# A change to a kernel

A Trainium2 kernel in raw Bass. Each change is traced through the code before it is run; then its result is given, and at the end why.

## The inputs

From the reference program:

~~~python
kernel_name = 'mk_flamingo_gated_d1_seqx_r4_baa6c3'
~~~

The reference program's inputs, by name, type and shape:

~~~text
x: float32 [64, 128, 256]
ctx_1024: float32 [64, 128, 256]
mask_BxS2_bf0: bool [64, 128]
g_xattn: float32 [1]
g_ffn: float32 [1]
L0_xattn_Wq: float32 [256, 1024]
L0_xattn_Wk: float32 [256, 1024]
L0_xattn_Wv: float32 [256, 1024]
L0_xattn_Wo: float32 [1024, 256]
L0_xattn_bo: float32 [256]
L0_ffn_w_gate: float32 [768, 256]
L0_ffn_w_up: float32 [768, 256]
L0_ffn_w_down: float32 [256, 768]
~~~

## The kernel

This version passes the check below. Parts that the changes do not touch are left out, as marked.

~~~python
from contextlib import ExitStack
import concourse.bass as bass
from concourse import mybir
ALU = mybir.AluOpType
ACT = mybir.ActivationFunctionType
F32 = mybir.dt.float32
F32R = mybir.dt.float32r
I16 = mybir.dt.int16
U16 = mybir.dt.uint16
U8 = mybir.dt.uint8
X = mybir.AxisListType.X
P = 128
NB = 4
HD = 64
# ... lines 15 to 24 left out
def wait(eng, s, n):
    if not isinstance(n, int) or n > 0:
        eng.wait_ge(s, n)
class Handover:
    def __init__(self, nc, st, G, D, KC, IC):
        def sb(name, shape, dt=F32):
            return st.enter_context(nc.sbuf_tensor(name, shape, dt, side="right"))
        def sem(name):
            return st.enter_context(nc.semaphore(name))
# ... lines 34 to 37 left out
        self.banks = [st.enter_context(nc.psum_tensor(n, [P, NB * P], F32)) for n in ("trans", "pv")]
# ... lines 39 to 42 left out
def attention(nc, x, ctx, mask, g_xattn, wq, wk, wv, wo, bo, w_ffn, ident, ones, x1_d, xn2_d, w_raw, amax_x, wd, hand):
    B, S, D = x.shape
    INNER = wq.shape[1]
    assert S == P and D == 2 * P and INNER % P == 0 and B % NB == 0
    KC = D // P
    NC = INNER // P
    G = B // NB
    U = G * NC
    T = NB * P
    VH = 512
# ... lines 53 to 80 stand in the diff
        def sem(name):
            return st.enter_context(nc.semaphore(name))
        w_hi = [sb(f"w{n}_hi", [P, KC * INNER], F32R) for n in "qkvo"]
# ... lines 84 to 92 left out
        v_sb = sb("v_sb", [P, NB, INNER])
        masked = sb("masked", [P, 2, NB, P])
        prob = sb("prob", [P, 2, 2, NB, P])
        probT = sb("probT", [P, 2, NB, P])
        neg_max = sb("neg_max", [P, 2, NB])
        psums = sb("psums", [P, 2, NB])
        rsums = sb("rsums", [P, 2, NB])
# ... lines 100 to 104 left out
        x1, xn2, x1_stored, xn2_stored = hand.x1, hand.xn2, hand.x1_stored, hand.xn2_stored
# ... lines 106 to 113 left out
        m_sum, m_dif, v_sum, m_sq, v_eps = (sb(n, [P, NB]) for n in ("m_sum", "m_dif", "v_sum", "m_sq", "v_eps"))
        rstd = sb("rstd", [P, NB])
        rstd2 = sb("rstd2", [P, NB])
# ... lines 117 to 122 stand in the diff
        w_loaded = [sem(f"w_loaded{i}") for i in range(len(PIECES))]
        w_high = sem("w_high")
        w_ready = sem("w_ready")
# ... lines 126 to 139 left out
        projected = [sem(f"projected{b}") for b in range(2)]
        copied = [sem(f"copied{b}") for b in range(2)]
        high_done = sem("high_done")
        scored = sem("scored")
        masked_done = sem("masked_done")
        max_done = sem("max_done")
        exp_done = sem("exp_done")
# ... lines 147 to 153 stand in the diff
        x1_ready = sem("x1_ready")
        wo_done = sem("wo_done")
        stats2_done = sem("stats2_done")
# ... lines 157 to 164 left out
        ffn_copied = sem("ffn_copied")
# ... lines 166 to 173 left out
        def wait_x1(eng, g):
            if isinstance(g, int) and g == 0:
                return
            eng.wait_ge(x1_ready, 2 * g)
        def drive(eng, step):
            for c in range(NC):
                step(0, c)
            with eng.Fori(1, G - 1) as i:
                for c in range(NC):
                    step(i, c)
            for c in range(NC):
# ... lines 185 to 195 stand in the diff
        def parts(g, c):
            u = g * NC + c
            if not isinstance(g, int):
                return u, True, True, True, True
            return u, u < U, 0 < u <= U, 2 <= u < U + 2, g < G - 1
        def w_stage(n):
            if n == 2:
                return v_sb[:, 2:2 + KC, :]
            a = w_raw[:, (n % 2) * KC * INNER:(n % 2 + 1) * KC * INNER] if n < 2 else w_raw[:, 0:KC * INNER]
            return a.rearrange("p (k n) -> p k n", k=KC if n < 2 else 1)
# ... lines 206 to 211 stand in the diff
        block = st.enter_context(nc.Block())
        @block.sync
        def _(sp):
# ... lines 215 to 218 left out
            def load_mask(g):
                rows = mask[bass.ds(g * NB, NB)].rearrange("(o b) k -> o b k", o=1)
                sp.dma_start(mask_u8[:], rows.broadcast_to([P, NB, P])).then_inc(mask_loaded, 16)
            def load_w(i):
                n, lo, hi = PIECES[i]
                if n < 3:
                    src = (wq, wk, wv)[n].rearrange("(c p) n -> p c n", p=P)[:, :, lo:hi]
                    to = staged(i)
                else:
                    src = wo.rearrange("(c p) n -> p c n", p=P)
                    to = w_raw[:, 0:KC * INNER].rearrange("p (c n) -> p c n", n=wo.shape[1])
                sp.dma_start(to, src).then_inc(w_loaded[i], 16)
# ... lines 231 to 241 left out
            sp.wait_ge(w_ready, 4)
# ... lines 243 to 248 left out
            def load_next(g):
                sp.wait_ge(mask_ready, g + 1)
                sp.wait_ge(projected[1], nth(g, 1)[1])
# ... lines 252 to 256 left out
            sp.wait_ge(w_ready, len(PIECES))
# ... lines 258 to 265 left out
            for b in range(2):
                sp.wait_ge(xn2_stored, 16 * (b + 1))
                sp.dma_start(hand.xin[:, b], xn2_d[:, b]).then_inc(hand.x_loaded[b], 16)
            store(G - 1)
        @block.gpsimd
        def _(gp):
            gp.memset(ident[:], 0.0).then_inc(ident_zero, 1)
# ... lines 273 to 278 left out
            for low in range(2):
                rows = slice(low * HALF, (low + 1) * HALF)
# ... lines 281 to 293 left out
            def step(g, c):
                u, new, soft, old, more = parts(g, c)
                if soft:
                    for h in range(2):
                        gp.wait_ge(recip_done, 2 * (u - 1) + h + 1)
                        pr = prob[:, (c + 1) % 2, h]
                        gp.tensor_tensor(pr, pr, rsums[:, h, :].rearrange("p (b o) -> p b o", o=1).broadcast_to([P, NB, P]),
                                         ALU.mult).then_inc(normed, 1)
# ... lines 302 to 306 left out
                if c == YC + 1 and new and not (isinstance(g, int) and g == 0):
                    make_rstd2(g - 1)
                if c == 5 and new and more:
# ... lines 310 to 315 left out
            for h in range(2):
                gp.wait_ge(recip_done, 2 * (U - 1) + h + 1)
                pr = prob[:, (NC - 1) % 2, h]
                gp.tensor_tensor(pr, pr, rsums[:, h, :].rearrange("p (b o) -> p b o", o=1).broadcast_to([P, NB, P]),
                                 ALU.mult).then_inc(normed, 1)
            make_rstd2(G - 1)
        @block.scalar
        def _(act):
            def w_high_part(i):
                act.wait_ge(w_loaded[i], 16)
                nc.scalar.activation(w_part(w_hi, i), staged(i), ACT.Copy).then_inc(w_high, 1)
            def high(g, i, n):
                b, before = nth(g, i)
# ... lines 329 to 347 stand in the diff
                    act.wait_ge(projected[b], before + 1)
                    wait(act, scored, 2 * u)
                    nc.scalar.activation(qT[:], proj[b][:], ACT.Copy, scale=SCALE).then_inc(copied[b], 1)
                nxt = c == NC - 1 and new and more
                ts = jobs_of(c, "t")
                if nxt:
                    for i, n in ts[:KC]:
# ... lines 355 to 360 stand in the diff
                    act.wait_ge(projected[b], before + 1)
                    wait(act, scored, 2 * u)
# ... lines 363 to 371 stand in the diff
                    wait(act, wo_done, u - 2)
                    nc.scalar.activation(o_hi[:], pv[:], ACT.Copy).then_inc(out_high, 1)
                if isinstance(g, int) and g == 0 and c < 3:
# ... lines 375 to 379 left out
            w_high_part(2)
            w_high_part(3)
# ... lines 382 to 407 stand in the diff
            def w_low_part(i):
                dve.wait_ge(w_high, i + 1)
                nc.vector.tensor_tensor(w_part(w_lo, i), staged(i), w_part(w_hi, i).bitcast(F32), ALU.subtract).then_inc(w_ready, 1)
# ... lines 411 to 435 left out
            def low(g, i, n, high_before):
                b, before = nth(g, i)
                dve.wait_ge(high_done, high_before + 1)
                nc.vector.tensor_tensor(t_lo[n // KC][:, n % KC, :], proj[b][:], t_hi[n // KC][:, n % KC, :].bitcast(F32),
                                        ALU.subtract).then_inc(copied[b], 1)
            def step(g, c):
                u, new, soft, old, more = parts(g, c)
                nxt = c == NC - 1 and new and more
                if soft:
                    for h in range(2):
                        n = 2 * (u - 1) + h + 1
                        dve.wait_ge(scored, n)
                        wait(dve, exp_done, NB * (n - 2))
                        nc.vector.tensor_tensor(masked[:, h], score[h][:], mask_add[:], ALU.add).then_inc(masked_done, 1)
                        dve.wait_ge(masked_done, n)
                        nc.vector.tensor_reduce(neg_max[:, h, :], masked[:, h], X, ALU.max, negate=True).then_inc(max_done, 1)
                        if nxt:
                            low(g, *jobs_of(c, "t")[h], 2 * KC * (g + 1) + h)
                if c == 0 and new:
                    dve.wait_ge(mask_loaded, 16 * (g + 1))
                    if isinstance(g, int) and g == 0:
                        dve.wait_ge(consts, 4)
                    for e in range(2):
                        last = nc.vector.scalar_tensor_tensor(mask_add[:, e::2], mask_u8[:, e::2], -FMAX,
                                                              causal[:, e:e + 1].broadcast_to([P, NB // 2, P]),
# ... lines 461 to 470 stand in the diff
                    nc.vector.reciprocal(rsums[:, 0, :], psums[:, 0, :]).then_inc(recip_done, 1)
                if new:
                    for i, n in jobs_of(c, "v"):
                        b, before = nth(g, i)
# ... lines 475 to 480 stand in the diff
                    layernorm_moments(g + 1)
                if c == 6 and new and more:
# ... lines 483 to 492 stand in the diff
                    dve.wait_ge(out_high, u - 1)
                    wait(dve, wo_done, u - 2)
                    nc.vector.tensor_tensor(o_lo[:], hand.banks[1][:], o_hi[:].bitcast(F32), ALU.subtract).then_inc(out_split, 1)
                if isinstance(g, int):
                    for work, n in beside.get((g, c), []):
                        work(n)
                if c == YC and new and not (isinstance(g, int) and g == 0):
                    second_stats(g - 1)
                if c == 4 and new and more:
                    layernorm_stats(g + 1)
                if c == YC + 3 and new and not (isinstance(g, int) and g == 0):
                    second_norm(g - 1)
                if c == NC - 1 and new and more and not (isinstance(g, int) and g == 0):
# ... lines 506 to 511 left out
            def weight_scales(n):
# ... lines 513 to 518 left out
                nc.vector.reciprocal(w_inv[:], w_scale[:]).then_inc(dequantised, 1)
# ... lines 520 to 535 left out
            def residual(g):
                dve.wait_ge(xres_ready, g)
                wait(dve, x1_stored, 16 * (g - 1))
                dve.wait_ge(wo_done, NC * g)
                for n in range(2):
                    rows = slice(n * NB // 2, (n + 1) * NB // 2)
                    nc.vector.scalar_tensor_tensor(x1[:, rows], y[:, rows], tg[:, 0:1],
                                                   xres[:, rows], ALU.mult, ALU.add).then_inc(x1_ready, 1)
# ... lines 544 to 560 left out
            for h in range(2):
                nc.vector.memset(score[h][:], 0.0).then_inc(score_zero, 1)
            w_low_part(0)
            normalise(0)
            w_low_part(1)
            for n in range(2 * KC):
                low(-1, first_job(n), n, n)
# ... lines 568 to 577 stand in the diff
                nc.vector.reciprocal(rsums[:, h, :], psums[:, h, :]).then_inc(recip_done, 1)
            def ffn_low_part(n):
                dve.wait_ge(ffn_high, n + 1)
                to, bank = ffn_weights(n, 1)
                nc.vector.tensor_tensor(to, bank, ffn_weights(n, 0)[0].bitcast(F32), ALU.subtract).then_inc(ffn_copied, 1)
            for h in range(2):
                n = 2 * (U - 1) + h + 1
                dve.wait_ge(scored, n)
                dve.wait_ge(exp_done, NB * (n - 2))
# ... lines 587 to 601 stand in the diff
            dve.wait_ge(xres_ready, G)
            dve.wait_ge(x1_stored, 16 * (G - 1))
            for n in range(2):
                rows = slice(n * NB // 2, (n + 1) * NB // 2)
                dve.wait_ge(half_out, n + 1)
                nc.vector.scalar_tensor_tensor(x1[:, rows], y[:, rows], tg[:, 0:1],
                                               xres[:, rows], ALU.mult, ALU.add).then_inc(x1_ready, 1)
            second_stats(G - 1)
            second_max(G - 2).then_inc(max_taken, 1)
# ... lines 611 to 617 stand in the diff
            pe.wait_ge(consts, 1)
            def product(b, before, stat, mov, n=KC):
                wait(pe, copied[b], before)
                passes = [(k, s, m) for k in range(n) for s, m in split(0, 1)]
                for j, (k, s, m) in enumerate(passes):
                    last = nc.tensor.matmul(proj[b][:], stat(s, k), mov(m, k), start=(j == 0), stop=(j == len(passes) - 1))
                last.then_inc(projected[b], 1)
            def weights_left(g, c, i, n):
                b, before = nth(g, i)
                w, t = (w_hi[n], w_lo[n]), (t_hi[n], t_lo[n])
                product(b, before, lambda s, k: w[s][:, k * INNER + c * P:k * INNER + (c + 1) * P], lambda m, k: t[m][:, k, :])
            def value(g, i, n):
                b, before = nth(g, i)
                e, half = n % NB, n // NB
                t, w = (t_hi[1], t_lo[1]), (w_hi[2], w_lo[2])
                product(b, before, lambda s, k: t[s][:, k, e * P:(e + 1) * P],
                        lambda m, k: w[m][:, k * INNER + half * VH:k * INNER + (half + 1) * VH])
            def transpose_in(g, i, n):
                b, before = nth(g, i)
                if n == 0:
                    pe.wait_ge(xn_ready, g + 2)
                if n == KC:
                    pe.wait_ge(ctx_loaded, 16 * (g + 2))
                wait(pe, copied[b], before)
                src = (xn, ctx_in)[n // KC]
# ... lines 643 to 654 stand in the diff
                    b, before = nth(g, i)
# ... lines 656 to 664 stand in the diff
                        scores_free(*then)
                    for h in range(2):
                        last = nc.tensor.matmul(pv[h * HD:(h + 1) * HD, b, :], v_sb[:, b, c * P + h * HD:c * P + (h + 1) * HD],
                                                probT[:, h, b, :], start=True, stop=True)
                last.then_inc(pv_done, 1)
            def scores(g, c, u):
                rows = [slice(h * HD, (h + 1) * HD) for h in range(2)]
                if isinstance(u, int) and u == 0:
                    pe.wait_ge(score_zero, 2)
                for b in range(NB):
                    late = 1 - b % 2
                    for half in (late, 1 - late):
                        keys = P if half == late else HALF
                        at = b * P + half * HALF
                        for h in range(2):
                            last = nc.tensor.matmul(score[h][half * HALF:(half + 1) * HALF, b, 0:keys], qT[rows[h], at:at + HALF],
                                                    kT[rows[h], b * P:b * P + keys], start=True, stop=True)
                            if b == NB - 1 and half != late:
                                last.then_inc(scored, 1)
            def out_product(u, c, o=(o_hi, o_lo), end=False):
                pe.wait_ge(out_split, u + 1)
                w = (w_hi[3], w_lo[3])
                for e in range(NB):
                    if end and e == NB // 2:
                        last.then_inc(half_out, 1)
                    for j, (s, m) in enumerate(split(0, 1)):
                        last = nc.tensor.matmul(y[:, e, :], o[s][:, e * P:(e + 1) * P], w[m][:, c * D:(c + 1) * D],
                                                start=(c == 0 and j == 0 and e % 2 == 0), stop=(c == NC - 1 and j == 2), skip_group_check=True)
                last.then_inc(half_out if end else wo_done, 1)
            def step(g, c):
                u, new, soft, old, more = parts(g, c)
                co = (c - 2) % NC
                nxt = c == NC - 1 and new and more
# ... lines 698 to 714 stand in the diff
                        wait_x1(pe, g)
# ... lines 716 to 740 stand in the diff
                    scores(g, c, u)
            for n in range(11 * NB):
                nc.tensor.transpose(trans[:, n % NB, :], ident[:], ident[:])
            for n in range(2 * KC):
                transpose_in(-1, first_job(n), n)
# ... lines 746 to 756 stand in the diff
                        at = W1 + (h * HI + e) * D + k * P
                    else:
# ... lines 759 to 786 stand in the diff
    with eng.Fori(1, G // 2 - 1) as i:
        step(2 * i, 0, False)
        step(2 * i + 1, 1, False)
    step(G - 2, 0, False)
    step(G - 1, 1, True)
def product(nc, bank, stat, mov, KC):
    passes = [(k, s, m) for k in range(KC) for s, m in split(0, 1)]
    for j, (k, s, m) in enumerate(passes):
        last = nc.tensor.matmul(bank, stat(s, k), mov(m, k), start=(j == 0), stop=(j == len(passes) - 1))
    return last
def gate_products(nc, w_raw, ident, ones, xn2_d, n_x_d, gate_d, wup, n_x, xT, stage, amax_x, ext_gate, s_x, G, hand):
    I, KC = wup[0].shape[2], wup[0].shape[1]
    D = KC * P
    IC, T = I // P, NB * P
    RING = IC
    W1 = IC * D
    with ExitStack() as st:
        def sb(name, shape, dt=F32):
            return st.enter_context(nc.sbuf_tensor(name, shape, dt))
        def sem(name):
            return st.enter_context(nc.semaphore(name))
        wgate, xin, x_loaded, x_transposed = hand.wgate, hand.xin, hand.x_loaded, hand.x_transposed
# ... lines 809 to 839 left out
        def _(sp):
# ... lines 841 to 853 left out
            sp.wait_ge(hand.x1_stored, 16 * G)
            sp.wait_ge(hand.xn2_stored, 16 * G)
# ... lines 856 to 864 left out
        def _(act):
            for n in range(len(w_jobs)):
                act.wait_ge(w_transposed, n + 1)
                to, bank = weights(n, 0)
                nc.scalar.activation(to, bank, ACT.Copy).then_inc(w_high, 1)
            def quantise_x(t):
                wait(act, x_split, 2 * t)
                for k in range(KC):
                    act.wait_ge(x_transposed, KC * t + k + 1)
                    nc.scalar.activation(n_full[:, k, :], tr[k][:], ACT.Copy, scale=inv_x[:, 0:1]).then_inc(x_int, 1)
            def widen_x(t, b, part):
                wait(act, product_done, IC * (t - 1))
                act.wait_ge(x_split, 2 * t + part + 1)
                nc.scalar.activation(xT[b][part][:], n_x[:, b, part], ACT.Copy).then_inc(x_ready, 1)
            def step(t, b, last):
                if not last:
                    quantise_x(t + 1)
                for n in range(IC):
# ... lines 883 to 886 left out
                    nc.scalar.activation(stage[b][:, n * T:(n + 1) * T], ring[n][:], ACT.Copy).then_inc(staged, 1)
# ... lines 888 to 891 left out
            for k in range(KC):
                for part in range(2):
# ... lines 894 to 897 left out
                    nc.scalar.activation(xT[0][part][:, k, :], n_x[:, 0, part, k, :], ACT.Copy).then_inc(first_ready if k < KC - 1 else x_ready, 1)
            two_buffers(act, G, step)
        @block.vector
        def _(dve):
# ... lines 902 to 908 left out
            v.reciprocal(inv_x[:], s_x[:]).then_inc(scale_step, 1)
            dve.wait_ge(scale_step, 2)
            def low_part(n):
                dve.wait_ge(w_high, n + 1)
                to, bank = weights(n, 1)
                v.tensor_tensor(to, bank, weights(n, 0)[0].bitcast(F32), ALU.subtract).then_inc(w_copied, 1)
# ... lines 915 to 939 left out
        def _(pe):
            for n, (k, h) in enumerate(w_jobs):
                if n == 0:
                    pe.wait_ge(amax_local, 1)
                    nc.tensor.transpose(ring[0][0:1, 0:P], a1[:], ident[:]).then_inc(amax_row, 1)
# ... lines 945 to 958 left out
            def step(t, b, last):
                first = isinstance(t, int) and t == 0
# ... lines 961 to 989 left out
def gate_scales(nc, ident, ones, gate_d, last_gate, ext_gate, s_x, s_g, k_g, k_p, s_p, G, N):
    with ExitStack() as st:
        def sb(name, shape, dt=F32):
            return st.enter_context(nc.sbuf_tensor(name, shape, dt))
        def sem(name):
            return st.enter_context(nc.semaphore(name))
# ... lines 996 to 999 left out
        rows = st.enter_context(nc.psum_tensor("rows_g", [P, P], F32))
# ... lines 1001 to 1019 left out
        with ExitStack() as st1:
            block = st1.enter_context(nc.Block())
            @block.tensor
            def _(pe):
                pe.wait_ge(local, 2)
                nc.tensor.transpose(rows[0:2, :], a1[:], ident[:]).then_inc(row_done, 1)
# ... lines 1026 to 1028 left out
            def _(act):
# ... lines 1030 to 1032 left out
            def _(dve):
# ... lines 1034 to 1042 left out
                v.tensor_reduce(tops[:], rows[0:2, :], X, ALU.max).then_inc(top_done, 1)
                dve.wait_ge(top_done, 1)
                v.tensor_scalar(spread[:], ident[0:2, 0:2], tops[:, 0:1], None, ALU.mult).then_inc(spread_done, 1)
# ... lines 1046 to 1059 left out
        with ExitStack() as st2:
# ... lines 1061 to 1068 left out
            loaded, rounded, sig_done, sig_int, prod_done, reduced, am_local, am_row, am_topped, am_all = (
                st2.enter_context(nc.semaphore(n)) for n in
# ... lines 1071 to 1075 left out
            def _(sp):
# ... lines 1077 to 1084 left out
            def _(pe):
                pe.wait_ge(slow_known, 1)
                with if_slow(pe):
                    pe.wait_ge(am_local, 1)
                    nc.tensor.transpose(rows[0:1, :], am1[:], ident[:]).then_inc(am_row, 1)
# ... lines 1090 to 1092 left out
            def _(act):
                act.wait_ge(slow_known, 1)
                with if_slow(act):
                    with act.Fori(0, G) as t:
                        act.wait_ge(loaded, 16 * t + 16)
                        nc.scalar.activation(n_g[:], gate[:], ACT.Copy, scale=k_g[:, 0:1]).then_inc(rounded, 1)
# ... lines 1099 to 1101 left out
            def _(dve):
                v = nc.vector
                dve.wait_ge(slow_known, 1)
                with if_slow(dve):
# ... lines 1106 to 1116 left out
                    v.tensor_reduce(am_top[:], rows[0:1, :], X, ALU.max).then_inc(am_topped, 1)
# ... lines 1118 to 1132 left out
    KC, T = wup[0].shape[1], NB * P
    for e in range(2):
        n = 2 * i + e
        last = product(nc, pair[:, e * T:(e + 1) * T], lambda s, k: wup[s][:, k, n * P:(n + 1) * P],
                       lambda m, k: xT[m][:, k, :], KC)
# ... lines 1138 to 1150 left out
def up_products(nc, n_x_d, gate_d, up_d, wup, n_x, xT, gate, sig, n_s, stage, n_p, ahead, amax_up, s_g, k_g, k_p, G, IC):
    T = NB * P
    KC = wup[0].shape[1]
# ... lines 1154 to 1156 left out
    with ExitStack() as st:
        def sb(name, shape, dt=F32):
            return st.enter_context(nc.sbuf_tensor(name, shape, dt))
        def sem(name):
            return st.enter_context(nc.semaphore(name))
# ... lines 1162 to 1183 left out
        def before(t, r, q):
# ... lines 1185 to 1188 left out
        def _(sp):
# ... lines 1190 to 1214 left out
        def _(act):
            def round_gate(t, h):
                wait(act, gate_loaded[h], 16 * t)
                wait(act, silu_int[h], t)
                nc.scalar.activation(n_g[:, h], gate[:, h], ACT.Copy, scale=k_g[:, 0:1]).then_inc(rounded[h], 1)
# ... lines 1220 to 1227 left out
            def keep(t, r, q, i):
# ... lines 1229 to 1233 left out
                to = stage[1 if isinstance(t, int) and t == G - 1 else 0]
                nc.scalar.activation(to[:, i * PN:(i + 1) * PN], pair[((r * PAIRS + i) % RING)][:], ACT.Copy).then_inc(staged, 1)
            def step(t, r, q):
                first = isinstance(t, int) and t == 0
# ... lines 1238 to 1251 left out
        def _(dve):
# ... lines 1253 to 1273 left out
        def _(gp):
# ... lines 1275 to 1286 left out
        def _(pe):
# ... lines 1288 to 1301 left out
def hidden_max(nc, ident, ones, n_x_d, n_u_d, up_d, wup, n_x, xT, up, n_u, hid, n_p, ahead, prefetch, amax_up, amax_hid, s_x, s_p, s_hid, G, N):
    KC, T = wup[0].shape[1], NB * P
# ... lines 1304 to 1314 left out
    def step_of(p):
        kind, n = order[p]
# ... lines 1317 to 1322 left out
    with ExitStack() as st:
        def sb(name, shape, dt=F32):
            return st.enter_context(nc.sbuf_tensor(name, shape, dt))
        def sem(name):
            return st.enter_context(nc.semaphore(name))
# ... lines 1328 to 1348 left out
        def _(sp):
# ... lines 1350 to 1367 left out
        def _(act):
# ... lines 1369 to 1390 left out
        def _(gp):
# ... lines 1392 to 1397 left out
        def _(dve):
# ... lines 1399 to 1439 left out
        def _(pe):
# ... lines 1441 to 1464 left out
def down_products(nc, loads, g_ffn, ident, ones, n_h, n_low, res, n_p, wd, out, amax_hid, s_hid, G, IC):
    D = wd[0].shape[1] // IC
    KC, T = D // P, NB * P
# ... lines 1468 to 1470 left out
    with ExitStack() as st:
        def sb(name, shape, dt=F32):
            return st.enter_context(nc.sbuf_tensor(name, shape, dt))
        def sem(name):
            return st.enter_context(nc.semaphore(name))
# ... lines 1476 to 1507 left out
        def _(sp):
# ... lines 1509 to 1531 left out
        def _(act):
# ... lines 1533 to 1555 left out
        def _(dve):
# ... lines 1557 to 1578 left out
            def result(t, b):
# ... lines 1580 to 1582 left out
                for h in range(2):
                    rows = slice(h * NB // 2, (h + 1) * NB // 2)
# ... lines 1585 to 1616 left out
        def _(pe):
# ... lines 1618 to 1646 left out
def program(nc, x, ctx, mask, g_xattn, g_ffn, wq, wk, wv, wo, bo, w_gate, w_up, w_down, out):
    B, S, D = x.shape
    I = w_up.shape[0]
    G, IC, KC, T = B // NB, I // P, D // P, NB * P
# ... lines 1651 to 1653 left out
        return nc.dram_tensor(name, shape, dt, kind="Internal").ap()
# ... lines 1655 to 1660 left out
    with ExitStack() as st:
        def sb(name, shape, dt=F32):
            return st.enter_context(nc.sbuf_tensor(name, shape, dt))
# ... lines 1664 to 1668 left out
        ident = sb("ident", [P, P])
# ... lines 1670 to 1673 left out
        hand = Handover(nc, before_n_p, G, D, KC, IC)
# ... lines 1675 to 1677 left out
        with ExitStack() as st1:
            def sb1(name, shape, dt=F32, side="left"):
                return st1.enter_context(nc.sbuf_tensor(name, shape, dt, side=side))
# ... lines 1681 to 1729 left out
~~~

## The check

Each version is built for the chip and then run in the instruction-level simulator with its race detector on. The run must end, and the outputs must be finite and agree with the reference within bounds. A version can fail by a data race, a semaphore race, a deadlock, NaN or inf, wrong values, a read of memory that it has not written, or a refusal by the build. The simulator fills memory that was never written with NaN and refuses most reads of bytes that still belong to an earlier tile.

## Change 1, to the kernel above

~~~diff
--- before.py
+++ after.py
@@ -53,28 +53,35 @@
     HALF = P // 2
     assert NC == 8 and INNER == 2 * VH
     YC = 3
+    V_JOBS = [(0,), (1, 2), (3,), (4,), (5,), (6,), (7,), ()]
     jobs = []
     for c in range(NC):
-        jobs += [(c, "q", 0)]
+        jobs += [(c, "turn", 0), (c, "q", 0)]
         if c == NC - 1:
             jobs += [(c, "t", n) for n in range(KC)]
-        jobs += [(c, "k", 0)]
-        if c < 2:
-            jobs += [(c, "v", 2 * c), (c, "v", 2 * c + 1)]
-        elif c < 6:
-            jobs += [(c, "v", NB + c - 2)]
+        jobs += [(c, "v", n) for n in V_JOBS[c]] + [(c, "k", 0)]
     jobs += [(NC - 1, "t", n) for n in range(KC, 2 * KC)]
     NJ = len(jobs)
     FIRST = 2 * KC
-    last_k = jobs.index((NC - 1, "k", 0))
     assert NJ % 2 == 0 and FIRST % 2 == 0
     def first_job(n):
         return NJ - FIRST + n
     def jobs_of(c, kind):
         return [(i, n) for i, (cc, k, n) in enumerate(jobs) if cc == c and k == kind]
+    no_turn = [jobs.index((c, "turn", 0)) for c in range(2)]
+    no_input = [i for i, (_, kind, _) in enumerate(jobs) if kind == "t"]
     def nth(g, i):
-        skipped = KC // 2 if isinstance(g, int) and g == G - 1 and i == last_k else 0
-        return i % 2, (FIRST + i) // 2 + (NJ // 2) * g - skipped
+        left_out = [a for a in no_turn if not isinstance(g, int) or g > 0 or g == 0 and a < i]
+        if isinstance(g, int) and g >= G - 1:
+            left_out += [a for a in no_input if g == G or a < i]
+        return i % 2, (FIRST + i) // 2 + (NJ // 2) * g - sum(a % 2 == i % 2 for a in left_out)
+    def turn_job(u):
+        if not isinstance(u, int):
+            return None
+        if u >= U:
+            b, before = nth(G, 0)
+            return b, before + u - U
+        return nth(u // NC, jobs_of(u % NC, "turn")[0][0])
     with ExitStack() as st:
         def sb(name, shape, dt=F32):
             return st.enter_context(nc.sbuf_tensor(name, shape, dt))
@@ -117,6 +124,8 @@
         mhalf = sb("mhalf", [P, NB])
         proj = [st.enter_context(nc.psum_tensor(f"proj{b}", [P, T], F32)) for b in range(2)]
         score = [st.enter_context(nc.psum_tensor(f"score{h}", [P, NB, P], F32)) for h in range(2)]
+        def halves(a):
+            return a[:].rearrange("p (h b q) -> p h b q", h=2, b=NB)
         trans, pv = (a[:].rearrange("p (b q) -> p b q", b=NB) for a in hand.banks)
         y = st.enter_context(nc.psum_tensor("y", [P, NB, D], F32))
         PIECES = [(0, 0, P), (1, 0, P), (2, 0, VH), (0, P, INNER), (1, P, INNER), (2, VH, INNER), (3, 0, KC * INNER)]
@@ -147,7 +156,7 @@
         recip_done = sem("recip_done")
         normed = sem("normed")
         transposed = sem("transposed")
-        probT_copied = [sem(f"probT_copied{h}") for h in range(2)]
+        first_copied = sem("first_copied")
         pv_done = sem("pv_done")
         out_high = sem("out_high")
         out_split = sem("out_split")
@@ -185,11 +194,11 @@
                 step(G - 1, c)
         HI = W1 // (KC * P) // 2
         ffn_jobs = [("gate", k, h) for k in range(KC) for h in range(2)] + [("down", i, 0) for i in range(HI)]
-        ffn_banks = [proj[0][:], proj[1][:]] + [a[:].rearrange("p b q -> p (b q)") for a in score]
+        ffn_banks = [proj[1][:]] + [a[:].rearrange("p b q -> p (b q)") for a in score]
         last_hi, last_lo = t_hi[0][:, 0, :], t_lo[0][:, 0, :]
         def ffn_weights(n, part):
             kind, k, h = ffn_jobs[n]
-            bank = ffn_banks[n % 4]
+            bank = ffn_banks[n % 3]
             if kind == "gate":
                 return hand.wgate[part][:, k, h * HI * P:(h + 1) * HI * P], bank[:, 0:HI * P]
             return wd[part][:, 2 * k * D:(2 * k + 2) * D], bank
@@ -206,6 +215,8 @@
         def w_part(a, i):
             n, lo, hi = PIECES[i]
             return a[n][:].rearrange("p (k n) -> p k n", k=KC if n < 3 else 1)[:, :, lo:hi]
+        def turn_bank(g, c, u):
+            return turn_job(u) if isinstance(u, int) else nth(g, jobs_of(c, "turn")[0][0])
         def staged(i):
             n, lo, hi = PIECES[i]
             return w_stage(n)[:, :, lo:hi]
@@ -329,19 +340,23 @@
                 act.wait_ge(projected[b], before + 1)
                 nc.scalar.activation(t_hi[n // KC][:, n % KC, :], proj[b][:], ACT.Copy).then_inc(high_done, 1)
             def exps(u, c, h):
-                wait(act, transposed, 2 * (u - 2) + h + 1)
+                wait(act, transposed, u - 1)
                 act.wait_ge(max_done, 2 * u + h + 1)
                 wait(act, normed, 2 * (u - 1) + h + 1)
                 for b in range(NB):
                     nc.scalar.activation(prob[:, c % 2, h, b, :], masked[:, h, b, :], ACT.Exp,
                                          bias=neg_max[:, h, b:b + 1],
                                          accum_out=psums[:, h, b:b + 1]).then_inc(exp_done, 1)
+            def copy_turned(u, b, before):
+                act.wait_ge(transposed, u + 1)
+                wait(act, pv_done, u)
+                nc.scalar.activation(probT[:, :, :, 0:HALF], halves(hand.banks[0]), ACT.Copy).then_inc(first_copied, 1)
+                act.wait_ge(projected[b], before + 1)
+                nc.scalar.activation(probT[:, :, :, HALF:P], halves(proj[b]), ACT.Copy).then_inc(copied[b], 1)
             def step(g, c):
                 u, new, soft, old, more = parts(g, c)
                 if old:
-                    act.wait_ge(transposed, 2 * (u - 2) + 1)
-                    wait(act, pv_done, u - 2)
-                    nc.scalar.activation(probT[:, 0], trans[:], ACT.Copy).then_inc(probT_copied[0], 1)
+                    copy_turned(u - 2, *turn_bank(g, c, u))
                 if new:
                     (i, _), = jobs_of(c, "q")
                     b, before = nth(g, i)
@@ -355,6 +370,7 @@
                         high(g, i, n)
                 if soft:
                     exps(u - 1, c + 1, 0)
+                    exps(u - 1, c + 1, 1)
                 if new:
                     (i, _), = jobs_of(c, "k")
                     b, before = nth(g, i)
@@ -363,9 +379,6 @@
                     nc.scalar.activation(kT[:], proj[b][:], ACT.Copy).then_inc(copied[b], 1)
                 if nxt:
                     high(g, *ts[KC])
-                if soft:
-                    exps(u - 1, c + 1, 1)
-                if nxt:
                     high(g, *ts[KC + 1])
                 if old:
                     act.wait_ge(pv_done, u - 1)
@@ -382,26 +395,22 @@
             act.wait_ge(small_loaded, 32)
             nc.scalar.activation(tg[:], tg[:], ACT.Tanh).then_inc(gate_ready, 1)
             drive(act, step)
-            def first_probT(u):
-                act.wait_ge(transposed, 2 * u + 1)
-                act.wait_ge(pv_done, u)
-                nc.scalar.activation(probT[:, 0], trans[:], ACT.Copy).then_inc(probT_copied[0], 1)
             def ffn_high_part(n):
                 act.wait_ge(ffn_transposed, n + 1)
                 to, bank = ffn_weights(n, 0)
                 nc.scalar.activation(to, bank, ACT.Copy).then_inc(ffn_high, 1)
-            first_probT(U - 2)
+            copy_turned(U - 2, *turn_job(U))
             exps(U - 1, NC - 1, 0)
             exps(U - 1, NC - 1, 1)
             act.wait_ge(pv_done, U - 1)
             act.wait_ge(wo_done, U - 2)
             nc.scalar.activation(o_hi[:], pv[:], ACT.Copy).then_inc(out_high, 1)
-            first_probT(U - 1)
-            for n in range(4):
+            copy_turned(U - 1, *turn_job(U + 1))
+            for n in range(3):
                 ffn_high_part(n)
             act.wait_ge(pv_done, U)
             nc.scalar.activation(last_hi, hand.banks[1][:], ACT.Copy).then_inc(out_high, 1)
-            for n in range(4, len(ffn_jobs)):
+            for n in range(3, len(ffn_jobs)):
                 ffn_high_part(n)
         @block.vector
         def _(dve):
@@ -461,10 +470,6 @@
                                                               ALU.mult, ALU.min)
                     last.then_inc(mask_ready, 1)
                     dve.wait_ge(mask_ready, g + 1)
-                if old:
-                    dve.wait_ge(transposed, 2 * (u - 2) + 2)
-                    wait(dve, pv_done, u - 2)
-                    nc.vector.tensor_copy(probT[:, 1], trans[:]).then_inc(probT_copied[1], 1)
                 if soft:
                     dve.wait_ge(exp_done, NB * (2 * (u - 1) + 1))
                     wait(dve, normed, 2 * (u - 1) - 1)
@@ -475,6 +480,10 @@
                         dve.wait_ge(projected[b], before + 1)
                         cols = slice((n // NB) * VH, (n // NB + 1) * VH)
                         nc.vector.tensor_copy(v_sb[:, n % NB, cols], proj[b][:]).then_inc(copied[b], 1)
+                if soft:
+                    dve.wait_ge(exp_done, NB * (2 * (u - 1) + 2))
+                    wait(dve, normed, 2 * (u - 1))
+                    nc.vector.reciprocal(rsums[:, 1, :], psums[:, 1, :]).then_inc(recip_done, 1)
                 if nxt:
                     low(g, *jobs_of(c, "t")[KC], 2 * KC * (g + 1) + KC)
                 if c == 5 and new and more:
@@ -483,10 +492,6 @@
                     normalise(g + 1)
                 if c == 2 and not (isinstance(g, int) and g == 0):
                     residual(g)
-                if soft:
-                    dve.wait_ge(exp_done, NB * (2 * (u - 1) + 2))
-                    wait(dve, normed, 2 * (u - 1))
-                    nc.vector.reciprocal(rsums[:, 1, :], psums[:, 1, :]).then_inc(recip_done, 1)
                 if nxt:
                     low(g, *jobs_of(c, "t")[KC + 1], 2 * KC * (g + 1) + KC + 1)
                 if old:
@@ -568,10 +573,6 @@
             w_low_part(2)
             w_low_part(3)
             drive(dve, step)
-            def second_probT(u):
-                dve.wait_ge(transposed, 2 * u + 2)
-                dve.wait_ge(pv_done, u)
-                nc.vector.tensor_copy(probT[:, 1], trans[:]).then_inc(probT_copied[1], 1)
             def reciprocals(u, h):
                 dve.wait_ge(exp_done, NB * (2 * u + h + 1))
                 dve.wait_ge(normed, 2 * u + h - 1)
@@ -587,15 +588,12 @@
                 nc.vector.tensor_tensor(masked[:, h], score[h][:], mask_add[:], ALU.add).then_inc(masked_done, 1)
                 dve.wait_ge(masked_done, n)
                 nc.vector.tensor_reduce(neg_max[:, h, :], masked[:, h], X, ALU.max, negate=True).then_inc(max_done, 1)
-            second_probT(U - 2)
             reciprocals(U - 1, 0)
             reciprocals(U - 1, 1)
             dve.wait_ge(out_high, U - 1)
             dve.wait_ge(wo_done, U - 2)
             nc.vector.tensor_tensor(o_lo[:], hand.banks[1][:], o_hi[:].bitcast(F32), ALU.subtract).then_inc(out_split, 1)
-            ffn_low_part(0)
-            second_probT(U - 1)
-            for n in range(1, 4):
+            for n in range(3):
                 ffn_low_part(n)
             dve.wait_ge(out_high, U)
             nc.vector.tensor_tensor(last_lo, hand.banks[1][:], last_hi.bitcast(F32), ALU.subtract).then_inc(out_split, 1)
@@ -611,7 +609,7 @@
             dve.wait_ge(max_taken, 1)
             second_norm(G - 1)
             second_max(G - 1)
-            for n in range(4, len(ffn_jobs)):
+            for n in range(3, len(ffn_jobs)):
                 ffn_low_part(n)
         @block.tensor
         def _(pe):
@@ -643,12 +641,19 @@
                 for e in range(NB):
                     last = nc.tensor.transpose(proj[b][:, e * P:(e + 1) * P], src[:, e, (n % KC) * P:(n % KC + 1) * P], ident[:])
                 last.then_inc(projected[b], 1)
-            def transpose_prob(u, c, h):
-                pe.wait_ge(normed, 2 * u + h + 1)
-                wait(pe, probT_copied[1 - h], u + h)
-                for b in range(NB):
-                    last = nc.tensor.transpose(trans[:, b, :], prob[:, c % 2, h, b, :], ident[:])
-                last.then_inc(transposed, 1)
+            def transpose_prob(u, c, b, before):
+                pe.wait_ge(normed, 2 * u + 2)
+                wait(pe, first_copied, u)
+                wait(pe, copied[b], before)
+                pe.nop(nofuse=True)
+                to = [halves(a) for a in (hand.banks[0], proj[b])]
+                for e in range(NB):
+                    for h in range(2):
+                        for r in range(2):
+                            rows = slice(r * HALF, (r + 1) * HALF)
+                            last = nc.tensor.transpose(to[r][:, h, e, :], prob[rows, c % 2, h, e, :], ident[rows, rows])
+                            if e == NB - 1 and h == 1:
+                                last.then_inc(projected[b] if r else transposed, 1)
             def scores_free(g, c, u):
                 for kind in "qk":
                     (i, _), = jobs_of(c, kind)
@@ -656,9 +661,15 @@
                     pe.wait_ge(copied[b], before + 1)
                 for h in range(2):
                     wait(pe, masked_done, 2 * (u - 1) + h + 1)
-            def times_v(u, c, then=None):
-                for h in range(2):
-                    pe.wait_ge(probT_copied[h], u + 1)
+            def times_v(u, c, b, before, then=None):
+                pe.wait_ge(first_copied, u + 1)
+                counts = {b: before + 1}
+                if c % 4 == 0 and then is not None:
+                    for i, n in jobs_of(then[1], "v"):
+                        bank, earlier = nth(then[0], i)
+                        counts[bank] = earlier + 1
+                for bank, n in counts.items():
+                    pe.wait_ge(copied[bank], n)
                 wait(pe, out_split, u)
                 for b in range(NB):
                     if then is not None and b == NB - 1:
@@ -698,17 +709,16 @@
                 ts = jobs_of(c, "t")
                 first = isinstance(g, int) and g == 0 and c == 0
                 second = isinstance(g, int) and g == 0 and c == 1
-                third = isinstance(g, int) and g == 0 and c == 2
                 oldest = not isinstance(g, int) or 3 <= u < U + 3
                 if first or second:
                     pe.wait_ge(w_ready, 1 if first else 4)
                 if old:
-                    transpose_prob(u - 2, co, 0)
+                    transpose_prob(u - 2, co, *turn_bank(g, c, u))
                 if new:
                     weights_left(g, c, jobs_of(c, "q")[0][0], 0)
                 if nxt:
                     transpose_in(g, *ts[0])
-                if oldest and c != NC - 2:
+                if oldest:
                     if isinstance(g, int) and u == 3:
                         pe.wait_ge(w_ready, 7)
                     if c == 3:
@@ -716,25 +726,20 @@
                     out_product(u - 3, (c - 3) % NC)
                 if nxt:
                     transpose_in(g, *ts[1])
-                if first or second:
-                    pe.wait_ge(w_ready, 2 if first else 5)
-                if new:
-                    weights_left(g, c, jobs_of(c, "k")[0][0], 1)
-                if old:
-                    transpose_prob(u - 2, co, 1)
-                if nxt:
-                    transpose_in(g, *ts[2])
-                if oldest and c == NC - 2:
-                    out_product(u - 3, (c - 3) % NC)
-                if first or third:
-                    pe.wait_ge(w_ready, 3 if first else 6)
+                if first:
+                    pe.wait_ge(w_ready, 3)
                 if new:
                     for i, n in jobs_of(c, "v"):
                         value(g, i, n)
+                if second:
+                    pe.wait_ge(w_ready, 5)
+                if new:
+                    weights_left(g, c, jobs_of(c, "k")[0][0], 1)
                 if nxt:
+                    transpose_in(g, *ts[2])
                     transpose_in(g, *ts[3])
                 if old:
-                    times_v(u - 2, co, (g, c, u) if new else None)
+                    times_v(u - 2, co, *turn_bank(g, c, u), (g, c, u) if new else None)
                 if new:
                     if not old:
                         scores_free(g, c, u)
@@ -746,11 +751,11 @@
             drive(pe, step)
             def ffn_transpose(n):
                 kind, k, h = ffn_jobs[n]
-                bank = ffn_banks[n % 4]
-                if n in (2, 3):
-                    pe.wait_ge(masked_done, 2 * (U - 1) + n - 1)
-                if n >= 4:
-                    pe.wait_ge(ffn_copied, n - 3)
+                bank = ffn_banks[n % 3]
+                if n in (1, 2):
+                    pe.wait_ge(masked_done, 2 * (U - 1) + n)
+                if n >= 3:
+                    pe.wait_ge(ffn_copied, n - 2)
                 pe.wait_ge(dequantised, 10 if kind == "gate" else 15)
                 for e in range(HI if kind == "gate" else 4):
                     if kind == "gate":
@@ -759,28 +764,26 @@
                         at = 2 * W1 + (e % 2) * (W1 // KC) + (2 * k + e // 2) * P
                     last = nc.tensor.transpose(bank[:, e * P:(e + 1) * P], w_raw[:, at:at + P], ident[:])
                 last.then_inc(ffn_transposed, 1)
-            transpose_prob(U - 2, NC - 2, 0)
+            transpose_prob(U - 2, NC - 2, *turn_job(U))
             out_product(U - 3, NC - 3)
-            transpose_prob(U - 2, NC - 2, 1)
-            for n in range(4):
+            for n in range(3):
                 ffn_transpose(n)
-            times_v(U - 2, NC - 2)
-            transpose_prob(U - 1, NC - 1, 0)
-            transpose_prob(U - 1, NC - 1, 1)
-            times_v(U - 1, NC - 1)
+            times_v(U - 2, NC - 2, *turn_job(U))
+            transpose_prob(U - 1, NC - 1, *turn_job(U + 1))
+            times_v(U - 1, NC - 1, *turn_job(U + 1))
             out_product(U - 2, NC - 2)
             out_product(U - 1, NC - 1, (last_hi, last_lo), True)
             pe.wait_ge(hand.x_loaded[0], 16)
             for k in range(KC):
                 if k == 0:
-                    pe.wait_ge(probT_copied[1], U)
+                    pe.wait_ge(first_copied, U)
                 for e in range(NB):
                     last = nc.tensor.transpose(hand.banks[k][:, e * P:(e + 1) * P], hand.xin[:, 0, e, k * P:(k + 1) * P], ident[:])
                 last.then_inc(hand.x_transposed, 1)
-            for n in range(4, len(ffn_jobs)):
+            for n in range(3, len(ffn_jobs)):
                 ffn_transpose(n)
             for n in range(7 * NB):
-                nc.tensor.transpose(score[1][:, n % NB, :], ident[:], ident[:])
+                nc.tensor.transpose(proj[0][:, n % NB * P:(n % NB + 1) * P], ident[:], ident[:])
 def two_buffers(eng, G, step):
     step(0, 0, False)
     step(1, 1, False)
~~~

### Trace

1. The diff, in order.
 - Job table: adds a "turn" job per c and `V_JOBS`, puts v before k, rewrites `nth`, adds `turn_job`. Touches all `projected[b]`/`copied[b]` counts.
 - `halves` views a bank as (h b q), q = 64.
 - `probT_copied` becomes `first_copied`.
 - `ffn_banks` drops to three: proj[1], score[0], score[1].
 - `turn_bank` is added.
 - ACT: `exps` waits `transposed` at u-1; `copy_turned` fills both halves of probT; h=1 exps move before the k copy.
 - ACT tail: three ffn parts first.
 - DVE: loses its probT copies; the h=1 reciprocal moves up; the tail follows.
 - PE: `transpose_prob` uses 64-row pieces into trans and proj[b]; `times_v` waits on `copied`; v precedes k; `third` goes; `out_product` moves up at c = 6.
 - PE tail: three ffn banks; the final dummy transposes go to proj[0].

2. Job indices. c0: turn 0, q 1, v0 2, k 3. c1: 4, q 5, v1 6, v2 7, k 8. c2: 9, q 10, v3 11, k 12. c3 to c6 hold four each (turns 13, 17, 21, 25). c7: turn 29, q 30, t0 31, t1 32, k 33, t2 34, t3 35. NJ = 36, FIRST = 4, so the assertion holds. PE's step issues turn, q, t0, `out_product`, t1, v, k, t2, t3, which is this order.

3. Counts. The preamble uses indices 32 to 35 at g = -1: bank 0 before 0, 1; bank 1 before 0, 1. At g = 0: q (1) is bank 1 before 2; v0 (2) is 6//2 - 1 = 2; v1 (6) is 5 - 2 = 3; k (8) is 6 - 2 = 4; q (10) is 5. The bank 0 sequence has no gap. In g = 1, turn 0 has 2 + 18 - 2 = 18, equal to the 2 + 16 real bank 0 jobs. In G-1, k (33) subtracts 1 for absent t0. `turn_job(U)` gives bank 0, 2 + 18G - 2 - 2 = 18G-2, matching the jobs that exist; U+1 adds one on the same bank. The counts agree.

4. Is the transpose legal? `nc.tensor.transpose(to[r][:, h, e, :], prob[rows, c % 2, h, e, :], ident[rows, rows])` has input [64,128], identity [64,64] and output [128,64]. Both inputs start at partition 0 or 64. The diagonal block of ident is an identity. PSUM output is fp32. `probT[:, :, :, 0:HALF]` is [128,2,4,64], as is `halves(...)`, and r selects the query half. Shapes and meaning agree.

5. Do the two row tiles collide? The Trainium skill's PSUM page forbids different row tiles in one bank at once. Here r = 0 writes only trans and r = 1 only proj[b], so concurrent pieces have separate banks. The previous full-array user of proj[b] has been drained, by `wait(pe, copied[b], before)`. The previous trans contents were read, by `first_copied` at u; `pe.nop(nofuse=True)` stands after the waits and before both streams. For u = 0 the earlier trans writers are the dummy transposes, many matmuls back; the TensorE page has matmuls start and complete in program order. Fp32 transposes of disjoint columns carry no accumulation.

6. Is trans read too early? `transposed` rises on the last r = 0 piece, and ACT then reads trans while the final r = 1 piece may still write proj[b], a different bank. ACT reads proj[b] only after `act.wait_ge(projected[b], before + 1)`. No collision.

7. Does `exps` overwrite prob while r = 1 still reads? `wait(act, transposed, u - 1)` for tile u does not cover the last r = 1 piece of tile u-2. However, ACT ran `copy_turned(u-2, ...)` in step u, before exps(u) in step u+1, and that waited on `projected[b]`. For u = 2, tile 0 was copied in step 2. In the tail, exps(U-1) follows `copy_turned(U-2)`. The suspicion closes on the projected wait.

8. probT and `times_v`. ACT writes probT after `wait(act, pv_done, u)`, so earlier reads are over. PE waits `first_copied` at u+1 and `copied[b]` at before+1 or more. Both halves are written before reading.

9. v_sb is the riskier reordering. v3 is produced at c = 2, the step where co = 0 first reads it. `c % 4 == 0` holds for co = 0 and adds v3's count: index 11 on bank 1, overriding the smaller turn 9 count. v2 (7) lies earlier on bank 1; v0 and v1 on bank 0 were drained before q (10). At c = 6, co = 4: v7 is index 27, bank 1, and v4, v5, v6 (15, 19, 23) are earlier there. Overwriting: v0 to v3 write columns 0 to 511 at c = 0 to 2; their last old reader, co = 3, ran at c = 5. v4 comes at c = 3; the old reader co = 7 ran at c = 1. DVE's projected wait follows those reads in PE order.

10. Weight readiness after losing `third`. v4 needs piece 5, that is w_ready 6. At u = 3 PE executes `pe.wait_ge(w_ready, 7)` before `out_product`, and v comes after. First step: w_ready 3 covers v0 and the k piece. Second: 5 before k. v2 overwrites staged piece 2 only after 3 was met. The `beside` table is left out; in the passing order 5 had to be met before the DVE v copies of c = 1, so it was raised in c = 0, and the new place waits later. For 7, DVE's step 2 needs PE only through its `times_v`, which precedes the wait at u = 3.

11. Is there a steady cycle? PE's turn in step u needs `normed` 2(u-2)+2, from the reciprocal DVE does in step u-1. That needs ACT's exps in step u-1, which need max from `scored` of step u-2. ACT's k copy now follows both exps; those wait for DVE masks that precede DVE's v copy, and for `normed` of the previous tile. Of the two exps, DVE's v copy waits only for h = 0. At c = 7, ACT does high t0, t1, exps, k, t2, t3; DVE does low t0, t1 in its soft loop, then the reciprocals and low t2, t3. No backward edge appears. `out_product(u-3)` at c = 6 waits for out_split u-2, raised in DVE's step u-1.

12. Semaphores. `copied[b]` is raised by ACT and DVE, but each job on a bank starts after the previous copy, so increments are in one chain. SP's `nth(g, 1)[1]` is 2 + 18g: all bank 1 jobs through t3 of the previous group, still the last ctx transpose. Whether the left-out parts of lines 231 to 256, or lines 411 to 435, hold other constants cannot be told; they are unchanged.

13. Tail. ffn 0 writes proj[1], whose last k copy was awaited in `scores_free`. ffn 1 and 2 wait masked_done 2(U-1)+1 and +2. ffn 3 waits ffn_copied 1, the low part of ffn 0. turn U waits copied[0] 18G-2, raised by the q copy of c = 7; U+1 waits one more, from `copy_turned(U-2)`. ACT's three high parts follow `copy_turned(U-1)`, and PE issued their transposes before `times_v(U-2)`, so no cycle. `out_product(U-1)` waits out_split U, reached after DVE's three low parts. x goes into trans after first_copied U, into pv after out_split U. The dummy transposes overwrite proj[0] after `times_v(U-1)` awaited its copy, and no ffn job uses that bank.

14. Weighing. No count, bank or buffer was left uncovered. The riskiest new access is exps writing prob past a `transposed` count that omits the last r = 1 read; ACT's earlier `act.wait_ge(projected[b], before + 1)` closes it. Remaining doubt lies in left-out lines and in how the race detector treats row tiles. The forecast is a pass.

Verdict before the run: it passes the check (chance of passing: 83 in 100).

### Result

The version passed the check. It also gave the right result on a Trainium2 chip.

## Why change 1 passed

A near version failed with a data race:

~~~text
RaceCondition: Single-core race (core 0)
READ(v_sb) without proper synchronization with prior op WRITE(v_sb) which is DVE instruction #44, but this READ is only synchronized with DVE instructions through #42.
Prior Instruction I-1272 : DVE TensorCopy wait:S[projected1]>=8 out=[dt.float32@v_sb_set+3072:[[4096, 128], [1, 512]]] in=[dt.float32@proj1_set:[[512, 128], [1, 512]]]  update:S[copied1]++1
[cut]
~~~

From that version to this one:

~~~diff
--- before.py
+++ after.py
@@ -646,4 +646,5 @@
                 wait(pe, first_copied, u)
                 wait(pe, copied[b], before)
+                pe.nop(nofuse=True)
                 to = [halves(a) for a in (hand.banks[0], proj[b])]
                 for e in range(NB):
@@ -663,5 +664,11 @@
             def times_v(u, c, b, before, then=None):
                 pe.wait_ge(first_copied, u + 1)
-                pe.wait_ge(copied[b], before + 1)
+                counts = {b: before + 1}
+                if c % 4 == 0 and then is not None:
+                    for i, n in jobs_of(then[1], "v"):
+                        bank, earlier = nth(then[0], i)
+                        counts[bank] = earlier + 1
+                for bank, n in counts.items():
+                    pe.wait_ge(copied[bank], n)
                 wait(pe, out_split, u)
                 for b in range(NB):
~~~

The easiest break is v3. `V_JOBS` moves it to c = 2, the same step in which `times_v` for co = 0 first reads `v_sb[:, 3, 0:512]`. It is job 11 on bank 1, with before (4 + 11)//2 = 7, so its copy is finished only at `copied[1]` 8.

The message fits: the DVE TensorCopy waits `S[projected1]>=8` and writes `v_sb_set+3072`, that is e = 3 at 1024 columns each, column 0.

The near version waited only `pe.wait_ge(copied[b], before + 1)` for the turn: job 9, bank 1, before 6, so 7. The q and k waits in `scores_free` are jobs 10 and 12, both on bank 0, so nothing covered v3. The cut message does not name the reader; it is likely the co = 0 `times_v`.

The passing lines set `counts[bank] = earlier + 1`, raising the wait to 8. For co = 4 they likewise cover v7, job 27, behind turn 25; that gap was not run.

Before the change v3 was job 7, produced at c = 1, and k at c = 2, job 9, waited for its bank before `times_v`. The deciding rule comes from the message and the code: PE's read must be ordered behind the DVE copy by a semaphore count that includes it.

The trace in hindsight. The forecast was right. Step 9 decided it: it found v3 made in the step where co = 0 first reads it, index 11 on bank 1 overriding the smaller turn 9 count, and closed v7 at index 27 the same way. 

Step 14 named exps on prob as the riskiest access; that one is closed by the `projected` wait as step 7 says, while the near run shows the v_sb read was the fragile place. Step 10 leaned on the left-out `beside` table and step 12 on unseen lines. The pass settles the stated doubt about how the race detector treats the row tiles, and the separate chip run gave the right result.

To carry over. When jobs sharing alternating banks are reordered, check for each moved producer whether some wait before its first reader still reaches that job's own count; a wait on an earlier job of the same bank falls short.
